# A change to a kernel

A Trainium2 kernel in raw Bass. Each change is traced through the code before it is run; then its result is given, and at the end why.

## The inputs

From the reference program:

~~~python
kernel_name = 'mk_flamingo_gated_d1_seqx_r4_5b9086'
~~~

The reference program's inputs, by name, type and shape:

~~~text
x: float32 [4, 512, 256]
ctx_1024: float32 [4, 512, 256]
g_xattn: float32 [1]
g_ffn: float32 [1]
L0_xattn_Wq: float32 [256, 256]
L0_xattn_bq: float32 [256]
L0_xattn_Wk: float32 [256, 256]
L0_xattn_bk: float32 [256]
L0_xattn_Wv: float32 [256, 256]
L0_xattn_bv: float32 [256]
L0_xattn_Wo: float32 [256, 256]
L0_xattn_bo: float32 [256]
L0_ffn_q_node_w: float32 [15, 256]
L0_ffn_q_node_b: float32 [15]
L0_ffn_q_w1: float32 [16, 256, 64]
L0_ffn_q_b1: float32 [16, 64]
L0_ffn_q_w2: float32 [16, 64, 256]
L0_ffn_q_b2: float32 [16, 256]
L0_ffn_k_node_w: float32 [15, 256]
L0_ffn_k_node_b: float32 [15]
L0_ffn_k_w1: float32 [16, 256, 64]
L0_ffn_k_b1: float32 [16, 64]
L0_ffn_k_w2: float32 [16, 64, 256]
L0_ffn_k_b2: float32 [16, 256]
L0_ffn_v_node_w: float32 [15, 256]
L0_ffn_v_node_b: float32 [15]
L0_ffn_v_w1: float32 [16, 256, 64]
L0_ffn_v_b1: float32 [16, 64]
L0_ffn_v_w2: float32 [16, 64, 256]
L0_ffn_v_b2: float32 [16, 256]
~~~

## The kernel

This version passes the check below. Parts that the changes do not touch are left out, as marked.

~~~python
import concourse.bass as bass
from concourse import mybir
from contextlib import ExitStack
F32 = mybir.dt.float32
BF16 = mybir.dt.bfloat16
I32 = mybir.dt.int32
ALU = mybir.AluOpType
ACT = mybir.ActivationFunctionType
AX = mybir.AxisListType
P = 128
B, S, D = 4, 512, 256
H, HD = 16, 16
TB = S // P
T = B * TB
KT = D // P
HG = 4
NG = H // HG
STRIP = 32
VW = HD + 1
VROW = H * VW + STRIP - VW
LEAVES, HID, DEPTH = 16, 64, 4
NODES = LEAVES - 1
SETS = 3
SLOTS = T + LEAVES - 1
NT = SETS * SLOTS
PAIRS = (SLOTS + 1) // 2
NP = SETS * PAIRS
LOADS = T // 2
GXR = 4
YSR = 4
EPS = 1e-5
MASKED = -1e30
Q_PARTS = [0, 0, 0, 1, 1, 2]
K_PARTS = [0, 1, 2, 0, 1, 0]
ROWS = HD * len(Q_PARTS)
ROWS_MAX = ROWS + 3
WIDTH = [S - P * j for j in range(TB)]
START = [sum(WIDTH[:j]) for j in range(TB)]
SEEN = sum(WIDTH)
MAX_UNITS = [(0, [0, 1, 2, 3]), (1, [0, 1]), (1, [2, 3])] + [(i, [h]) for i in (2, 3) for h in range(HG)]
EXP_UNITS = [(j, [h]) for j in (0, 1) for h in range(HG)] + [(2, [0, 1]), (2, [2, 3]), (3, [0, 1, 2, 3])]
NU = len(MAX_UNITS)
assert NU == len(EXP_UNITS)
MAX_BANKS, EXP_BANKS = 2, 3
PV_LAG = 3
LOAD_LEAD = 3
WARM = {0: 10, 1: 6}
MAX_FROM = 8
LN_STEPS = 21
LN_AT, X2T_AT, NODE_AT = 1, 30, 35
XT_AT, CT_AT, Q_AT, K_AT = 2, 6, 11, 18
def build(nc, x, ctxt, g_x, g_f, wq, bq, wk, bk, wv, bv, wo, bo, trees, out):
# ... lines 53 to 55 left out
    parts_dram = nc.dram_tensor("parts_dram", (B, 2, 3, D, S), BF16, kind="Internal").ap()
    xs_dram = [nc.dram_tensor(f"xs_dram{s}", (B * S, D), F32, kind="Internal").ap() for s in range(SETS)]
    ys_dram = [nc.dram_tensor(f"ys_dram{s}", (SLOTS * P, D), F32, kind="Internal").ap() for s in range(SETS)]
    stack = ExitStack()
    with stack:
        def sb(name, shape, dt=F32):
            return stack.enter_context(nc.sbuf_tensor(name, shape, dt))
        def pb(name, shape, dt=F32):
            return stack.enter_context(nc.psum_tensor(name, shape, dt))
        def sem(name):
            return stack.enter_context(nc.semaphore(name))
        X = sb("X", [P, T, D])
        XS = sb("XS", [P, T, D])
        XT = sb("XT", [P, KT, S])
        CT = sb("CT", [P, KT, S])
        WQT = sb("WQT", [P, KT, D])
        WKT = sb("WKT", [P, KT, D])
        WVT = sb("WVT", [P, KT, D])
        WOT = sb("WOT", [P, KT, D])
        NODET = sb("NODET", [P, KT, SETS * NODES])
        B1T = sb("B1T", [2 * HID, SETS * LEAVES])
        Q32 = sb("Q32", [P, 4, S])
        PARTS = sb("PARTS", [P, 4, 3, S], BF16)
        QK = sb("QK", [P, 2, 2, H * S], BF16)
        VA = sb("VA", [P, 2, TB, VROW])
        PT = sb("PT", [P, 2, HG, SEEN])
        AT = sb("AT", [P, NG, S])
        OT = sb("OT", [P, 2, S])
        ident = sb("ident", [P, P])
        identb = sb("identb", [P, P], BF16)
# ... lines 86 to 88 left out
        onesb = sb("onesb", [P, P], BF16)
# ... lines 90 to 96 left out
        tg = sb("tg", [P, 2])
        stats = sb("stats", [P, T, 6])
# ... lines 99 to 102 left out
        MX = sb("MX", [P, 2, NG, TB, HG])
        MR = sb("MR", [P, 2, TB, H])
        MP = sb("MP", [P, TB, 3, H], BF16)
        MT = sb("MT", [3 * H, S], BF16)
        SC = sb("SC", [P, T, SETS * NODES])
        POSI = sb("POSI", [P, T * SETS], I32)
        LEAFI = MX[:, :, :, :, :].rearrange("p n g t h -> p (n g t h)").bitcast(I32)[:, 0:NT]
        CX = [XS[:, TB * (B - 1):TB * B, :]] * (B - 1) + [Q32[:, 0:2, :].rearrange("p c (t d) -> p (c t) d", d=D)]
        pt0 = PT[:, 0, :, :].rearrange("p h s -> p (h s)")
        pt1 = PT[:, 1, :, :].rearrange("p h s -> p (h s)")
        RAW = [pt0[:, KT * D * n:KT * D * (n + 1)].rearrange("p (a d) -> p a d", a=KT) for n in range(4)]
        RAWN = pt1[0:SETS * NODES, 0:D]
        RAWB1 = pt1[0:SETS * LEAVES, D:D + 2 * HID]
        AOT = AT[:, 0:KT, :]
        AO = AT[:, KT:2 * KT, :].rearrange("p c (t d) -> p (c t) d", d=D)
        W1 = QK[:, 0, :, :].rearrange("p a n -> p (a n)").bitcast(F32)[:, 0:SETS * LEAVES * 2 * HID]
        W2 = [QK[:, 1, 0, :].bitcast(F32), QK[:, 1, 1, :].bitcast(F32), pt0[:, 0:LEAVES * D]]
        used = [0]
        def carve(region, cols, dt=F32):
            words = cols * (2 if dt == BF16 else 4) // 4
            used[0] += words
            part = region[:, used[0] - words:used[0]]
            return part if dt == F32 else part.bitcast(dt)
        vaf = VA[:, :, :, :].rearrange("p a t c -> p (a t c)")
        atf = AT[:, :, :].rearrange("p g s -> p (g s)")
        def va(n, t):
            return VA[:, n, t, 0:H * VW].rearrange("p (h c) -> p h c", c=VW)
        TS = T * SETS
        GO = carve(vaf, TS * NODES + 0, BF16).rearrange("p (n k) -> p n k", k=NODES)
        LV = [carve(vaf, TS * 2 ** d, BF16).rearrange("p (n k) -> p n k", k=2 ** d) for d in (1, 2, 3, 4)]
        ONE16 = carve(vaf, LEAVES)
        TOT = carve(vaf, SETS * LEAVES)
        CEND = carve(vaf, SETS * LEAVES)
        BEG = carve(vaf, SETS * LEAVES)
        POSF = carve(vaf, TS)
        ENDS = carve(vaf, SETS * LEAVES)
        LEAFOF = carve(vaf, TS)
        LEAFF = carve(vaf, SETS * SLOTS)
        assert used[0] <= vaf.shape[1] and SLOTS % 2
        used[0] = 0
        CUM = [carve(atf, TS * LEAVES, BF16) for _ in range(2)]
        RK = carve(atf, TS * LEAVES)
        used[0] = 0
        GX = Q32[:, :, :].rearrange("p c s -> p (c s)").rearrange("p (n k d) -> p n k d", n=GXR, k=2)
        GXS = XT[:, :, :].rearrange("p k s -> p (k s)").rearrange("p (n k a c) -> p n k a c", n=2, k=2, a=2)
        GXT = carve(pt1, T * D)
        W1S = carve(pt1, 2 * 2 * 2 * HID).rearrange("p (n k d) -> p n k d", n=2, k=2)
        HT = carve(pt1, 2 * 2 * P).rearrange("p (n k d) -> p n k d", n=2, k=2)
        assert used[0] <= pt1.shape[1]
        used[0] = 0
        partsf = PARTS[:, :, :, :].rearrange("p c n s -> p (c n s)").bitcast(F32)
        LEQ = carve(partsf, SETS * SLOTS * LEAVES, BF16)
        POSY = carve(partsf, TS, I32)
        YS = carve(partsf, YSR * 2 * D).rearrange("p (n k d) -> p n k d", n=YSR, k=2)
        YQ = [region[:, 0:T // 2 * D].rearrange("p (t d) -> p t d", d=D) for region in (vaf, atf)]
        YV = QK[:, 1, 0, :].bitcast(F32).rearrange("p (t d) -> p t d", t=T)
        def y_rows(s, t):
            return (YQ[t // (T // 2)][:, t % (T // 2), :], XS[:, t, :], YV[:, t, :])[s]
        YT = [XT, CT]
        PR = Q32[:, 0:2, :]
        PRT = Q32[:, 2:4, :]
# ... lines 164 to 167 left out
        ps_exp = pb("ps_exp", [P, EXP_BANKS, 512])
        ps_max = pb("ps_max", [P, MAX_BANKS, 512])
        ps_pv = pb("ps_pv", [P, 512])
        ps_a = pb("ps_a", [P, 512])
        ps_d = pb("ps_d", [P, 512])
        def ps_y(i):
            return ps_a if i % 2 == 0 else ps_d
        def ps_prt(n):
            return ps_pv[:, :] if n % 2 == 0 else ps_exp[:, 2, :]
# ... lines 177 to 188 left out
        a_full, a_free = sem("a_full"), sem("a_free")
        d_full, d_free = sem("d_full"), sem("d_free")
        xn_ready = sem("xn_ready")
        chain_dve, chain_act, chain_pool = sem("chain_dve"), sem("chain_act"), sem("chain_pool")
        parts_ready = sem("parts_ready")
# ... lines 194 to 198 left out
        exp_full, exp_free = sem("exp_full"), sem("exp_free")
# ... lines 200 to 205 left out
        sel_ready, rank_full, pos_ready, leaf_ready, pos_y_ready = (
            sem(n) for n in ("sel_ready", "rank_full", "pos_ready", "leaf_ready", "pos_y_ready"))
# ... lines 208 to 215 left out
        def front(b, names):
            return [(bank, (name, b, m)) for name in names for m, bank in enumerate("dd" if name == "v" else "ad")]
        def back(b):
            return [("a", ("aot", b, 0)), ("d", ("aot", b, 1)), ("d", ("o", b, 0)), ("d", ("o", b, 1))]
        def scores(b):
            return [("a", ("x2t", b, 0)), ("d", ("x2t", b, 1)), ("d", ("n", b, 0))]
        uses = [("a", ("w", 0)), ("d", ("w", 1)), ("a", ("w", 2)), ("d", ("w", 3)),
# ... lines 223 to 241 left out
        turn = {}
# ... lines 243 to 246 left out
        filled = dict(a=a_full, d=d_full)
        bank_of = {what: bank for bank, what in uses}
        scratch = dict(a=ps_a, d=ps_d)
        def maxima_due(n):
            return max(0, min(NU * NG, (n + 1 - MAX_FROM) * NU * NG // (NU * NG - MAX_FROM)))
        def claim(pe, what):
            if turn[what]:
                pe.wait_ge(emptied[bank_of[what]], turn[what])
            return scratch[bank_of[what]]
        def slots(p):
            first = SLOTS * (p // PAIRS) + 2 * (p % PAIRS)
            return [first] if p % PAIRS == PAIRS - 1 else [first, first + 1]
        def turned_at(u):
            s, n = divmod(u, LOADS)
            return n if s == 0 else PAIRS * (s - 1) + LOADS + 5 + n
# ... lines 262 to 265 left out
        def rows(p):
            first = 2 * P * (p % PAIRS)
            return slice(first, first + P * len(slots(p)))
        block = stack.enter_context(nc.Block())
        @block.sync
        def _(sp):
# ... lines 272 to 283 left out
            def bounce_out(b):
                for c in range(4):
                    sp.wait_ge(parts_ready, 4 * b + c + 1)
                    sp.dma_start(parts_dram[b, c // 2, :, P * (c % 2):P * (c % 2 + 1), :].rearrange("n p s -> p n s"),
                                 PARTS[:, c, :, :]).then_inc(parts_out[c // 2], 16)
            def bounce_in(b):
                if b >= 2:
                    sp.wait_ge(exp_full, NU * NG * (b - 1))
                for s, used in enumerate((Q_PARTS, K_PARTS)):
                    sp.wait_ge(parts_out[s], 32 * (b + 1))
                    for g, n in enumerate(used):
                        sp.dma_start(QK[g:ROWS:len(used), b % 2, s, :].rearrange("p (h s) -> p h s", h=H),
                                     parts_dram[b, s, n].rearrange("(h p) s -> p h s", p=HD)).then_inc(qk_in[b % 2], 16)
            def load_ctx(b):
                sp.wait_ge(a_full, turn["ct", b - 1, 0] + 1)
                sp.wait_ge(d_full, turn["ct", b - 1, 1] + 1)
                if b == B - 1:
                    sp.wait_ge(parts_ready, 4 * b)
                sp.dma_start(CX[b], cr[b]).then_inc(c_in[b], 16)
            def load_minus_max(b):
                sp.wait_ge(a_free, turn["m", b] + 1)
                for n in range(3):
                    sp.dma_start(QK[ROWS + n:ROWS + n + 1, b % 2, 0, :].rearrange("p (h s) -> p h s", h=H),
                                 MT[H * n:H * (n + 1), :]).then_inc(mt_in[b % 2], 16)
# ... lines 308 to 314 left out
            for b in range(B):
# ... lines 316 to 323 left out
                if b == B - 2:
                    sp.wait_ge(exp_full, NU * NG * (B - 1))
                    for s in range(SETS):
                        sp.dma_start(W1[:, LEAVES * 2 * HID * s:LEAVES * 2 * HID * (s + 1)].rearrange("p (l n) -> p l n", l=LEAVES),
                                     trees[s][2].rearrange("l (p j) h -> p l (j h)", j=2)).then_inc(w1_in, 16)
            for s in range(SETS):
                if s == 0:
                    sp.wait_ge(exp_full, NU * NG * B)
                if s == 2:
                    sp.wait_ge(pv_done, TB * NG * B)
                sp.dma_start(W2[s][0:HID, :].rearrange("p (l d) -> p l d", l=LEAVES),
                             trees[s][4].rearrange("l h d -> h l d")).then_inc(w2_in[s], 16)
                sp.dma_start(W2[s][HID:HID + 1, :], trees[s][5].rearrange("(a l) d -> a (l d)", a=1)).then_inc(w2_in[s], 16)
            for i in range(NP + GXR + 1):
                for u in loads.get(i, []):
                    s, n = divmod(u, LOADS)
                    if u == 0:
                        sp.wait_ge(leaf_ready, 1)
                    sp.wait_ge(xs_out[s], 16 * T)
                    if u >= GXR:
                        sp.wait_ge(xt_full, u - GXR + 1)
# ... lines 345 to 358 left out
        def _(pool):
            links = 0
            def link(ins):
                nonlocal links
                links += 1
                ins.then_inc(chain_pool, 1)
                pool.wait_ge(chain_pool, links)
            made = 0
            def const(ins):
                nonlocal made
                made += 1
                ins.then_inc(consts, 1)
                pool.wait_ge(consts, made)
# ... lines 372 to 390 left out
            def split(b):
                for c in range(4):
                    bank, what = ("a", "d")[c % 2], (("q", "k")[c // 2], b, c % 2)
                    pool.wait_ge(emptied[bank], turn[what] + 1)
                    link(nc.gpsimd.tensor_tensor(Q32[:, c, :], Q32[:, c, :], PARTS[:, c, 0, :], ALU.subtract))
                    link(nc.gpsimd.tensor_copy(PARTS[:, c, 1, :], Q32[:, c, :]))
                    nc.gpsimd.tensor_tensor(PARTS[:, c, 2, :], Q32[:, c, :], PARTS[:, c, 1, :],
                                            ALU.subtract).then_inc(parts_ready, 1)
                    pool.wait_ge(parts_ready, 4 * b + c + 1)
            split(0)
            split(1)
            pool.wait_ge(small_in, 16 * SMALLS)
            pool.wait_ge(tanh_done, 1)
            nc.gpsimd.tensor_scalar(bob[:, :], bob[:, :], tg[:, 0:1], None, ALU.mult).then_inc(bob_ready, 1)
            pool.wait_ge(bob_ready, 1)
            for b in range(B):
                pool.wait_ge(xn_ready, XN1_TURN(b))
                xb = X[:, TB * b:TB * (b + 1), :]
                nc.gpsimd.tensor_tensor(xb, xb, bob[:, :].unsqueeze(1).to_broadcast([P, TB, D]), ALU.add).then_inc(xb_ready, 1)
                if b + 2 < B:
                    split(b + 2)
            pool.wait_ge(xn_ready, XN2_TURN(B - 1))
            pool.wait_ge(pos_ready, 1)
            for s in range(SETS):
                for t in range(T):
                    c = t * SETS + s
                    if s:
                        ahead = t // 2 - 2 if s == 1 else 10 + 3 * t // 4
                        if ahead > 0:
                            pool.wait_ge(h_full, ahead)
                    nc.gpsimd.indirect_dma_start(
                        out=xs_dram[s][:, :], out_offset=bass.IndirectOffsetOnAxis(ap=POSI[:, c:c + 1], axis=0),
                        in_=XS[:, t, :], in_offset=None).then_inc(xs_out[s], 16)
            for s in range(SETS):
                if s == 0:
                    pool.wait_ge(pos_y_ready, 1)
                for n in range(YSR):
                    pool.wait_ge(y_out[n], 16 * len(range(n, PAIRS * (s + 1), YSR)))
                for t in range(T):
                    c = t * SETS + s
                    if s < SETS - 1:
                        pool.wait_ge(y_full, min(PAIRS * (s + 1) + 4 + t, NP - 1))
                    nc.gpsimd.indirect_dma_start(
                        out=y_rows(s, t), out_offset=None, in_=ys_dram[s][:, :],
# ... lines 435 to 437 left out
        def _(act):
# ... lines 439 to 441 left out
            def small(dst, src):
                act.dma_start(dst, src).then_inc(small_in, 16)
# ... lines 444 to 454 left out
            def evac(what, dst, src, func=ACT.Copy, **kw):
                act.wait_ge(a_full, turn[what] + 1)
                nc.scalar.activation(dst, src, func, **kw).then_inc(a_free, 1)
# ... lines 458 to 463 left out
            def evac_parts(what, c, s):
                act.wait_ge(a_full, turn[what] + 1)
                nc.scalar.activation(Q32[:, c, :], ps_a[:, :], ACT.Identity, bias=bias[:, s, 0:1], scale=QSCALE[s])
                nc.scalar.activation(PARTS[:, c, 0, :], ps_a[:, :], ACT.Identity, bias=bias[:, s, 0:1],
                                     scale=QSCALE[s]).then_inc(a_free, 1)
            def evac_xt(b):
                if b:
                    act.wait_ge(d_full, turn["k", b - 1, 1] + 1)
                evac(("xt", b, 0), XT[:, 0, :], ps_a[:, :])
            def evac_ct(b):
                if b:
                    act.wait_ge(d_full, turn["v", b - 1, 1] + 1)
                evac(("ct", b, 0), CT[:, 0, :], ps_a[:, :])
            def evac_q(b):
                if b == 0:
                    act.wait_ge(bias_done, 1)
                else:
                    act.wait_ge(parts_ready, 4 * b)
                    act.wait_ge(parts_out[0], 32 * b)
                    act.wait_ge(parts_out[1], 32 * b)
                evac_parts(("q", b, 0), 0, 0)
            def evac_k(b):
                evac_parts(("k", b, 0), 2, 1)
            def evac_minus_max(b):
                if b:
                    act.wait_ge(mt_in[(b - 1) % 2], 48 * ((b - 1) // 2 + 1))
                evac(("m", b), MT[:, :], ps_a[0:3 * H, 0:S // 2].bitcast(BF16))
            def evac_pv(b, hg):
                grp = NG * b + hg
                act.wait_ge(pv_done, TB * (grp + 1))
                if grp >= 2:
                    act.wait_ge(d_full, turn["t", (grp - 2) // NG, (grp - 2) % NG] + 1)
                nc.scalar.activation(OT[:, grp % 2, :], ps_pv[:, :], ACT.Copy).then_inc(ot_ready, 1)
# ... lines 497 to 502 left out
            for b in range(B):
                for hg in range(NG):
# ... lines 505 to 507 left out
                    for u, (j, heads) in enumerate(EXP_UNITS):
# ... lines 509 to 511 left out
                        nc.scalar.activation(
                            PT[:, grp % 2, heads[0]:heads[-1] + 1, START[j]:START[j] + w],
                            ps_exp[:, k % EXP_BANKS, 0:w * len(heads)].rearrange("p (h s) -> p h s", h=len(heads)),
                            ACT.Exp).then_inc(exp_free, 1)
                        if hg and u == PV_LAG:
                            evac_pv(b, hg - 1)
# ... lines 518 to 529 left out
                if b + 1 < B:
                    evac_minus_max(b + 1)
                if b:
                    act.wait_ge(d_full, turn["o", b - 1, 1] + 1)
                evac(("aot", b, 0), AOT[:, 0, :], ps_a[:, :])
            evac(("x2t", B - 1, 0), XT[:, 0, :], ps_a[:, :])
            act.wait_ge(leaf_ready, 1)
            for i in range(NP + 1):
                if i in turns:
# ... lines 539 to 577 left out
        def _(pe):
            pe.wait_ge(consts, 2)
            def transposes(what, srcs, idn=ident, dt=F32):
                ps = claim(pe, what)
                ps = ps[:, :] if dt == F32 else ps[:, :].bitcast(dt)
                at = 0
                for src in srcs:
                    k, m = src.shape[0], src.shape[1]
                    last = nc.tensor.transpose(ps[0:m, at:at + k], src, idn[0:k, 0:k])
                    at += k
                last.then_inc(filled[bank_of[what]], 1)
# ... lines 589 to 594 left out
            def turn_x(b):
                pe.wait_ge(xn_ready, XN1_TURN(b))
                for k in range(KT):
                    transposes(("xt", b, k), [XS[:, TB * b + t, P * k:P * (k + 1)] for t in range(TB)])
            def turn_ctx(b):
                pe.wait_ge(c_in[b], 16)
                for k in range(KT):
                    transposes(("ct", b, k), [CX[b][:, t, P * k:P * (k + 1)] for t in range(TB)])
            def project(b, nm, wt, src, what):
                for m in range(KT):
                    ps = claim(pe, (nm, b, m))
                    if m == 0:
                        pe.wait_ge(a_free, turn[what, b, 0] + 1)
                        pe.wait_ge(d_free, turn[what, b, 1] + 1)
                    for k in range(KT):
                        last = nc.tensor.matmul(ps[:, :], wt[:, k, P * m:P * (m + 1)], src[:, k, :],
                                                start=(k == 0), stop=(k == KT - 1))
                    last.then_inc(filled[bank_of[nm, b, m]], 1)
            def project_q(b):
                project(b, "q", WQT, XT, "xt")
            def project_k(b):
                project(b, "k", WKT, CT, "ct")
            def project_v(b):
                for u in range(2):
                    ps = claim(pe, ("v", b, u))
                    for t in range(2):
                        for k in range(KT):
                            last = nc.tensor.matmul(ps[:, D * t:D * (t + 1)],
                                                    CT[:, k, P * (2 * u + t):P * (2 * u + t + 1)], WVT[:, k, :],
                                                    start=(k == 0), stop=(k == KT - 1))
                    last.then_inc(d_full, 1)
            def q_of(b, h, rows, lo, hi):
                return QK[0:rows, b % 2, 0, S * h + lo:S * h + hi]
            def k_of(b, h, rows, lo, hi):
                return QK[0:rows, b % 2, 1, S * h + lo:S * h + hi]
# ... lines 630 to 665 left out
            def pv(b, hg, j):
                grp = NG * b + hg
                if hg == 0 and j == 0:
                    pe.wait_ge(d_free, turn["v", b, 1] + 1)
                if j == 0 and grp:
                    pe.wait_ge(ot_ready, grp)
                last = max(u for u, (jj, _) in enumerate(EXP_UNITS) if jj == j)
                pe.wait_ge(exp_free, NU * grp + last + 1)
                for h in range(HG):
                    last = nc.tensor.matmul(ps_pv[STRIP * h:STRIP * (h + 1), P * j:S],
# ... lines 676 to 679 left out
            def minus_max(b):
                pe.wait_ge(mp_ready, b + 1)
                transposes(("m", b), [MP[:, t, :, :].rearrange("p n h -> p (n h)") for t in range(TB)], identb, BF16)
            def by_token(b, hg):
                pe.wait_ge(ot_ready, NG * b + hg + 1)
                transposes(("t", b, hg), [OT[:, (NG * b + hg) % 2, P * j:P * (j + 1)] for j in range(TB)])
            def back_pe(b):
                pe.wait_ge(d_free, turn["t", b, NG - 1] + 1)
                for k in range(KT):
                    transposes(("aot", b, k), [AO[:, t, P * k:P * (k + 1)] for t in range(TB)])
                for u in range(2):
                    ps = claim(pe, ("o", b, u))
                    if u == 0:
                        pe.wait_ge(a_free, turn["aot", b, 0] + 1)
                        pe.wait_ge(d_free, turn["aot", b, 1] + 1)
                    for t in range(2):
                        for k in range(KT):
                            last = nc.tensor.matmul(ps[:, D * t:D * (t + 1)],
                                                    AOT[:, k, P * (2 * u + t):P * (2 * u + t + 1)], WOT[:, k, :],
                                                    start=(k == 0), stop=(k == KT - 1))
                    last.then_inc(d_full, 1)
            def second_norm_pe(b):
                pe.wait_ge(xn_ready, XN2_TURN(b))
                for k in range(KT):
                    transposes(("x2t", b, k), [XS[:, TB * b + t, P * k:P * (k + 1)] for t in range(TB)])
            def node_scores_pe(b):
                ps = claim(pe, ("n", b, 0))
                pe.wait_ge(a_free, turn["x2t", b, 0] + 1)
                pe.wait_ge(d_free, turn["x2t", b, 1] + 1)
                w = SETS * NODES
                for t in range(TB):
                    for k in range(KT):
                        last = nc.tensor.matmul(ps[:, w * t:w * (t + 1)], XT[:, k, P * t:P * (t + 1)], NODET[:, k, :],
                                                start=(k == 0), stop=(k == KT - 1))
                last.then_inc(d_full, 1)
            for b in range(2):
                turn_x(b)
# ... lines 717 to 755 left out
                if b + 2 < B:
                    project_v(b + 2)
                back_pe(b)
            second_norm_pe(B - 1)
            node_scores_pe(B - 1)
            pe.wait_ge(sel_ready, 1)
            w = SETS * LEAVES
            sel, cum = LV[3].rearrange("p n k -> p (n k)"), CUM[1]
            for half in range(2):
                ps = ps_exp[:, half, 0:T // 2 * w]
                nc.tensor.matmul(ps, trib[:, :], sel[:, T // 2 * w * half:T // 2 * w * (half + 1)], start=True,
                                 stop=False, skip_group_check=True)
                lo = w if half == 0 else 0
                nc.tensor.matmul(ps[:, lo:T // 2 * w], onesb[:, :],
                                 cum[:, T // 2 * w * half + lo - w:T // 2 * w * (half + 1) - w], start=False,
                                 stop=True, skip_group_check=True)
            nc.tensor.matmul(ps_exp[:, 2, 0:w], onesb[:, :], cum[:, w * (T - 1):w * T], start=True,
                             stop=True).then_inc(rank_full, 1)
            pe.wait_ge(w1_in, 48)
            pe.wait_ge(leaf_ready, 1)
            leaf = {}
            for i in range(NP + 2):
# ... lines 778 to 860 left out
        def _(dve):
            links = 0
            def link(ins):
                nonlocal links
                links += 1
                ins.then_inc(chain_dve, 1)
                dve.wait_ge(chain_dve, links)
# ... lines 868 to 892 left out
            def normed(n):
                return nc.vector.tensor_scalar(XS[:, n, :], X[:, n, :], mv[:, n, 0:1], y0[:, n:n + 1],
                                               ALU.subtract, ALU.mult)
            def second_norm(b, step):
                if step < LN_STEPS:
                    row_stats(TB * b, TB * (b + 1), step)
                elif step < LN_STEPS + TB:
                    ins = normed(TB * b + step - LN_STEPS)
                    if step == LN_STEPS + TB - 1:
                        ins.then_inc(xn_ready, 1)
            def norm_in(b):
                if b == B - 1:
                    dve.wait_ge(a_full, turn["ct", b - 1, 0] + 1)
                    dve.wait_ge(d_full, turn["ct", b - 1, 1] + 1)
                for t in range(TB):
                    last = normed(TB * b + t)
                last.then_inc(xn_ready, 1)
            def evac(what, fn):
                dve.wait_ge(d_full, turn[what] + 1)
                fn().then_inc(d_free, 1)
            def copy(dst, src):
                return lambda: nc.vector.tensor_copy(dst, src)
            wide = ps_d[:, :].rearrange("p (a s) -> p a s", a=KT)
            def evac_parts(what, c, s):
                dve.wait_ge(d_full, turn[what] + 1)
                for dst in (Q32[:, c, :], PARTS[:, c, 0, :]):
                    last = nc.vector.tensor_scalar(dst, ps_d[:, :], QSCALE[s], bias[:, s, 1:2], ALU.mult, ALU.add)
                last.then_inc(d_free, 1)
            def evac_xt(b):
                evac(("xt", b, 1), copy(XT[:, 1, :], ps_d[:, :]))
            def evac_ct(b):
                evac(("ct", b, 1), copy(CT[:, 1, :], ps_d[:, :]))
            def evac_q(b):
                if b:
                    dve.wait_ge(parts_ready, 4 * b)
                    dve.wait_ge(parts_out[0], 32 * b)
                    dve.wait_ge(parts_out[1], 32 * b)
                evac_parts(("q", b, 1), 1, 0)
            def evac_k(b):
                evac_parts(("k", b, 1), 3, 1)
            def evac_v(b):
                if b >= 2:
                    dve.wait_ge(pv_done, TB * NG * (b - 1))
                for u in range(2):
                    dve.wait_ge(d_full, turn["v", b, u] + 1)
                    for t in range(2):
                        last = nc.vector.tensor_tensor(va(b % 2, 2 * u + t)[:, :, 0:HD],
                                                       ps_d[:, D * t:D * (t + 1)].rearrange("p (h c) -> p h c", h=H),
                                                       bvb[:, :].rearrange("p (h c) -> p h c", h=H), ALU.add)
                    last.then_inc(d_free, 1)
            def take_max(b, n):
                hg, (i, heads) = n // NU, MAX_UNITS[n % NU]
                k = NU * NG * b + n
                dve.wait_ge(max_full, k + 1)
                w = P * (i + 1)
                nc.vector.tensor_reduce(MX[:, b % 2, hg, i, heads[0]:heads[-1] + 1],
                                        ps_max[:, k % MAX_BANKS, 0:w * len(heads)].rearrange("p (h s) -> p h s", h=len(heads)),
                                        AX.X, ALU.max).then_inc(max_free, 1)
            def split_max(b):
                dve.wait_ge(max_free, NU * NG * (b + 1))
                if b:
                    dve.wait_ge(a_full, turn["m", b - 1] + 1)
                mx = MX[:, b % 2, :, :, :].rearrange("p g t h -> p t g h")
                r = [MR[:, n, :, :].rearrange("p t (g h) -> p t g h", g=NG) for n in range(2)]
                m = [MP[:, :, n, :].rearrange("p t (g h) -> p t g h", g=NG) for n in range(3)]
                for t in range(TB):
                    last = nc.vector.tensor_scalar(r[0][:, t], mx[:, t], -1.0, None, ALU.mult)
                link(last)
                link(nc.vector.tensor_copy(MP[:, :, 0, :], MR[:, 0, :, :]))
                link(nc.vector.tensor_tensor(MR[:, 1, :, :], MR[:, 0, :, :], MP[:, :, 0, :], ALU.subtract))
                link(nc.vector.tensor_copy(MP[:, :, 1, :], MR[:, 1, :, :]))
                nc.vector.tensor_tensor(MP[:, :, 2, :], MR[:, 1, :, :], MP[:, :, 1, :],
                                        ALU.subtract).then_inc(mp_ready, 1)
            def normalise(b, hg):
                if hg == 0 and b:
                    dve.wait_ge(a_full, turn["aot", b - 1, 0] + 1)
                    dve.wait_ge(d_full, turn["aot", b - 1, 1] + 1)
                dve.wait_ge(d_full, turn["t", b, hg] + 1)
                o = ps_d[:, :].rearrange("p (n c) -> p n c", c=STRIP)
                link(nc.vector.reciprocal(rden[:, :], o[:, :, HD]))
                nc.vector.tensor_tensor(
                    AO[:, :, HG * HD * hg:HG * HD * (hg + 1)].rearrange("p t (h c) -> p t h c", c=HD),
                    o[:, :, 0:HD].rearrange("p (t h) c -> p t h c", h=HG),
                    rden[:, :].rearrange("p (t h) -> p t h", h=HG).unsqueeze(3).to_broadcast([P, TB, HG, HD]),
                    ALU.mult).then_inc(d_free, 1)
            def evac_back(b):
                dve.wait_ge(tanh_done, 1)
                evac(("aot", b, 1), copy(AOT[:, 1, :], ps_d[:, :]))
                dve.wait_ge(xb_ready, b + 1)
                xb = X[:, TB * b:TB * (b + 1), :]
                for u in range(2):
                    evac(("o", b, u), lambda: nc.vector.scalar_tensor_tensor(
                        out=xb[:, 2 * u:2 * u + 2, :], in0=wide, scalar=tg[:, 0:1], in1=xb[:, 2 * u:2 * u + 2, :],
                        op0=ALU.mult, op1=ALU.add))
                dve.wait_ge(d_free, turn["o", b, 1] + 1)
            def evac_scores(b):
                w = SETS * NODES
                dve.wait_ge(d_full, turn["n", b, 0] + 1)
                for t in range(TB):
                    last = nc.vector.tensor_tensor(SC[:, TB * b + t, :], ps_d[:, w * t:w * (t + 1)], nbb[:, :], ALU.add)
                last.then_inc(d_free, 1)
            dve.wait_ge(x_in[0], 16)
            for step in range(LN_STEPS):
                row_stats(0, TB, step)
            norm_in(0)
            dve.wait_ge(bias_in, 32)
            nc.vector.tensor_scalar(bias[:, 0, :], bias[:, 0, :], QSCALE[0], None, ALU.mult).then_inc(bias_done, 1)
            dve.wait_ge(bias_done, 1)
            dve.wait_ge(small_in, 16 * SMALLS)
# ... lines 1002 to 1019 left out
            for k in range(NU * NG):
                take_max(0, k)
            split_max(0)
            for b in range(B):
                if b + 2 < B:
                    norm_in(b + 2)
                for k in range(NU * NG + PV_LAG):
# ... lines 1027 to 1044 left out
                            evac(("x2t", b - 1, 1), copy(XT[:, 1, :], ps_d[:, :]))
                        if k == NODE_AT + 2:
                            evac_scores(b - 1)
                if b + 1 < B:
                    split_max(b + 1)
                normalise(b, NG - 1)
                if b + 2 < B:
                    evac_v(b + 2)
                evac_back(b)
            for step in range(LN_STEPS + TB):
                second_norm(B - 1, step)
            evac(("x2t", B - 1, 1), copy(XT[:, 1, :], ps_d[:, :]))
            evac_scores(B - 1)
            def fin_row(r):
                dve.wait_ge(o_full, r + 1)
                nc.vector.scalar_tensor_tensor(out=X[:, r, :], in0=ps_y(r)[:, 0:D], scalar=rd[:, r % 2, 1:2],
                                               in1=X[:, r, :], op0=ALU.mult, op1=ALU.add).then_inc(out_ready, 1)
            link(nc.vector.memset(ONE16, 1.0))
            link(nc.vector.memset(HT[HID:HID + 1, :, :, :], 1.0))
            go = SC[:, :, :].rearrange("p t n -> p (t n)")
            link(nc.vector.tensor_scalar(GO.rearrange("p n k -> p (n k)"), go, 0.0, None, ALU.is_ge))
            link(nc.vector.tensor_copy(LV[0][:, :, 1], GO[:, :, 0]))
            link(nc.vector.tensor_scalar(LV[0][:, :, 0], GO[:, :, 0], -1.0, 1.0, ALU.mult, ALU.add))
            for d in range(1, DEPTH):
                child = LV[d].rearrange("p n (k c) -> p n k c", c=2)
                link(nc.vector.tensor_tensor(child[:, :, :, 1], LV[d - 1], GO[:, :, 2 ** d - 1:2 ** (d + 1) - 1], ALU.mult))
                link(nc.vector.tensor_tensor(child[:, :, :, 0], LV[d - 1], child[:, :, :, 1], ALU.subtract))
            sel = LV[3].rearrange("p n k -> p (n k)")
            w = SETS * LEAVES
            src = sel
            for d in range(DEPTH):
                dst, m = CUM[d % 2], w * 2 ** d
                nc.vector.tensor_copy(dst[:, 0:m], src[:, 0:m])
                last = nc.vector.tensor_tensor(dst[:, m:], src[:, m:], src[:, 0:T * w - m], ALU.add)
                if d == DEPTH - 1:
                    last.then_inc(sel_ready, 1)
                else:
                    link(last)
                src = dst
            dve.wait_ge(rank_full, 1)
            link(nc.vector.tensor_copy(TOT, ps_exp[:, 2, 0:w]))
            for s in range(SETS):
                lo, hi = LEAVES * s, LEAVES * (s + 1)
                last = nc.vector.tensor_tensor_scan(CEND[:, lo:hi], ONE16, TOT[:, lo:hi], 0.0, ALU.mult, ALU.add)
            link(last)
            link(nc.vector.tensor_tensor(BEG, CEND, TOT, ALU.subtract))
            for half in range(2):
                last = nc.vector.scalar_tensor_tensor(
                    out=RK.rearrange("p (t n) -> p t n", t=T)[:, T // 2 * half:T // 2 * (half + 1), :],
                    in0=BEG.unsqueeze(1).to_broadcast([P, T // 2, w]), scalar=1.0,
                    in1=ps_exp[:, half, 0:T // 2 * w].rearrange("p (t n) -> p t n", n=w), op0=ALU.mult, op1=ALU.add)
            link(last)
            link(nc.vector.tensor_tensor(RK, RK, sel, ALU.mult))
            link(nc.vector.tensor_reduce(POSF, RK.rearrange("p (n k) -> p n k", k=LEAVES), AX.X, ALU.add))
            nc.vector.tensor_copy(POSI[:, :], POSF).then_inc(pos_ready, 1)
            leaf_row = iota_row[:, 0:LEAVES]
            link(nc.vector.tensor_scalar(LEAFOF[:, 0:LEAVES], leaf_row, 1.0 / P, None, ALU.add))
            for s in range(SETS):
# ... lines 1103 to 1113 left out
            nc.vector.scalar_tensor_tensor(
                out=LEAFI.rearrange("p (s n) -> p s n", s=SETS),
                in0=iota_row[:, 0:SLOTS].unsqueeze(1).to_broadcast([P, SETS, SLOTS]), scalar=1.0 - T,
                in1=LEAFF.rearrange("p (s n) -> p s n", s=SETS), op0=ALU.add, op1=ALU.max).then_inc(leaf_ready, 1)
            link(nc.vector.tensor_tensor(RK.rearrange("p (n k) -> p n k", k=LEAVES), LV[3],
                                         leaf_row.unsqueeze(1).to_broadcast([P, TS, LEAVES]), ALU.mult))
# ... lines 1120 to 1124 left out
            def leaves_of(i):
                return [nc.vector.value_load(LEAFI[0:1, j:j + 1], min_val=max(0, j % SLOTS - T + 1),
                                             max_val=min(LEAVES - 1, j % SLOTS)) for j in slots(i)]
# ... lines 1128 to 1173 left out
QSCALE = [HD ** -0.5, 1.0]
SMALLS = 4 + 3
def XN1_TURN(b):
    return [1, 2, 3, 4][b]
def XN2_TURN(b):
    return [5, 6, 7, 8][b]
_INS = (["x", "ctx_1024", "g_xattn", "g_ffn"]
        + [f"L0_xattn_{n}" for n in ("Wq", "bq", "Wk", "bk", "Wv", "bv", "Wo", "bo")]
        + [f"L0_ffn_{t}_{n}" for t in "qkv" for n in ("node_w", "node_b", "w1", "b1", "w2", "b2")])
def kernel(**inputs):
# ... lines 1184 to 1189 left out
    for name in _INS:
        a = _np.ascontiguousarray(inputs[name])
        arrays[f"in_{name}_dram"] = a
        args.append(nc.dram_tensor(f"in_{name}_dram", a.shape, _mybir.dt.from_np(a.dtype), kind="ExternalInput").ap())
    out = nc.dram_tensor("out_dram", (B, S, D), _mybir.dt.float32, kind="ExternalOutput").ap()
# ... lines 1195 to 1199 left out
~~~

## The check

Each version is built for the chip and then run in the instruction-level simulator with its race detector on. The run must end, and the outputs must be finite and agree with the reference within bounds. A version can fail by a data race, a semaphore race, a deadlock, NaN or inf, wrong values, a read of memory that it has not written, or a refusal by the build. The simulator fills memory that was never written with NaN and refuses most reads of bytes that still belong to an earlier tile.

## Change 1, to the kernel above

~~~diff
--- before.py
+++ after.py
@@ -46,7 +46,8 @@
 LOAD_LEAD = 3
 WARM = {0: 10, 1: 6}
 MAX_FROM = 8
-LN_STEPS = 21
+LN_STEPS = 17
+ROUTE_STEPS = 9
 LN_AT, X2T_AT, NODE_AT = 1, 30, 35
 XT_AT, CT_AT, Q_AT, K_AT = 2, 6, 11, 18
 def build(nc, x, ctxt, g_x, g_f, wq, bq, wk, bk, wv, bv, wo, bo, trees, out):
@@ -128,8 +129,11 @@
         def va(n, t):
             return VA[:, n, t, 0:H * VW].rearrange("p (h c) -> p h c", c=VW)
         TS = T * SETS
-        GO = carve(vaf, TS * NODES + 0, BF16).rearrange("p (n k) -> p n k", k=NODES)
-        LV = [carve(vaf, TS * 2 ** d, BF16).rearrange("p (n k) -> p n k", k=2 ** d) for d in (1, 2, 3, 4)]
+        q32f = Q32[:, :, :].rearrange("p c s -> p (c s)")
+        GO = carve(q32f, TS * NODES, BF16).rearrange("p (n k) -> p n k", k=NODES)
+        LV = [carve(q32f, TS * 2 ** d, BF16).rearrange("p (n k) -> p n k", k=2 ** d) for d in (1, 2, 3, 4)]
+        CUM = carve(q32f, TS * LEAVES, BF16)
+        used[0] = 0
         ONE16 = carve(vaf, LEAVES)
         TOT = carve(vaf, SETS * LEAVES)
         CEND = carve(vaf, SETS * LEAVES)
@@ -140,7 +144,6 @@
         LEAFF = carve(vaf, SETS * SLOTS)
         assert used[0] <= vaf.shape[1] and SLOTS % 2
         used[0] = 0
-        CUM = [carve(atf, TS * LEAVES, BF16) for _ in range(2)]
         RK = carve(atf, TS * LEAVES)
         used[0] = 0
         GX = Q32[:, :, :].rearrange("p c s -> p (c s)").rearrange("p (n k d) -> p n k d", n=GXR, k=2)
@@ -216,7 +219,7 @@
         def front(b, names):
             return [(bank, (name, b, m)) for name in names for m, bank in enumerate("dd" if name == "v" else "ad")]
         def back(b):
-            return [("a", ("aot", b, 0)), ("d", ("aot", b, 1)), ("d", ("o", b, 0)), ("d", ("o", b, 1))]
+            return [("a", ("aot", b, 0)), ("d", ("aot", b, 1)), ("d", ("o", b, 0)), ("a", ("o", b, 1))]
         def scores(b):
             return [("a", ("x2t", b, 0)), ("d", ("x2t", b, 1)), ("d", ("n", b, 0))]
         uses = [("a", ("w", 0)), ("d", ("w", 1)), ("a", ("w", 2)), ("d", ("w", 3)),
@@ -338,7 +341,7 @@
                 for u in loads.get(i, []):
                     s, n = divmod(u, LOADS)
                     if u == 0:
-                        sp.wait_ge(leaf_ready, 1)
+                        sp.wait_ge(pos_y_ready, 1)
                     sp.wait_ge(xs_out[s], 16 * T)
                     if u >= GXR:
                         sp.wait_ge(xt_full, u - GXR + 1)
@@ -410,8 +413,8 @@
                 if b + 2 < B:
                     split(b + 2)
             pool.wait_ge(xn_ready, XN2_TURN(B - 1))
-            pool.wait_ge(pos_ready, 1)
             for s in range(SETS):
+                pool.wait_ge(pos_ready, 1 if s == 0 else 2)
                 for t in range(T):
                     c = t * SETS + s
                     if s:
@@ -530,7 +533,7 @@
                 if b + 1 < B:
                     evac_minus_max(b + 1)
                 if b:
-                    act.wait_ge(d_full, turn["o", b - 1, 1] + 1)
+                    act.wait_ge(a_full, turn["o", b - 1, 1] + 1)
                 evac(("aot", b, 0), AOT[:, 0, :], ps_a[:, :])
             evac(("x2t", B - 1, 0), XT[:, 0, :], ps_a[:, :])
             act.wait_ge(leaf_ready, 1)
@@ -684,9 +687,13 @@
                 pe.wait_ge(ot_ready, NG * b + hg + 1)
                 transposes(("t", b, hg), [OT[:, (NG * b + hg) % 2, P * j:P * (j + 1)] for j in range(TB)])
             def back_pe(b):
+                if b == B - 1:
+                    hold(2)
                 pe.wait_ge(d_free, turn["t", b, NG - 1] + 1)
                 for k in range(KT):
                     transposes(("aot", b, k), [AO[:, t, P * k:P * (k + 1)] for t in range(TB)])
+                if b == B - 1:
+                    hold(3)
                 for u in range(2):
                     ps = claim(pe, ("o", b, u))
                     if u == 0:
@@ -697,7 +704,11 @@
                             last = nc.tensor.matmul(ps[:, D * t:D * (t + 1)],
                                                     AOT[:, k, P * (2 * u + t):P * (2 * u + t + 1)], WOT[:, k, :],
                                                     start=(k == 0), stop=(k == KT - 1))
-                    last.then_inc(d_full, 1)
+                    last.then_inc(filled[bank_of["o", b, u]], 1)
+            def hold(n):
+                for _ in range(n):
+                    nc.tensor.matmul(ps_max[:, 0, :], identb[:, :], onesb[:, :].unsqueeze(1).to_broadcast([P, TB, P]),
+                                     start=True, stop=True)
             def second_norm_pe(b):
                 pe.wait_ge(xn_ready, XN2_TURN(b))
                 for k in range(KT):
@@ -756,20 +767,26 @@
                 if b + 2 < B:
                     project_v(b + 2)
                 back_pe(b)
-            second_norm_pe(B - 1)
-            node_scores_pe(B - 1)
-            pe.wait_ge(sel_ready, 1)
             w = SETS * LEAVES
-            sel, cum = LV[3].rearrange("p n k -> p (n k)"), CUM[1]
-            for half in range(2):
+            sel = LV[3].rearrange("p n k -> p (n k)")
+            def rank(half):
                 ps = ps_exp[:, half, 0:T // 2 * w]
                 nc.tensor.matmul(ps, trib[:, :], sel[:, T // 2 * w * half:T // 2 * w * (half + 1)], start=True,
                                  stop=False, skip_group_check=True)
                 lo = w if half == 0 else 0
                 nc.tensor.matmul(ps[:, lo:T // 2 * w], onesb[:, :],
-                                 cum[:, T // 2 * w * half + lo - w:T // 2 * w * (half + 1) - w], start=False,
+                                 CUM[:, T // 2 * w * half + lo - w:T // 2 * w * (half + 1) - w], start=False,
                                  stop=True, skip_group_check=True)
-            nc.tensor.matmul(ps_exp[:, 2, 0:w], onesb[:, :], cum[:, w * (T - 1):w * T], start=True,
+            pe.wait_ge(sel_ready, 1)
+            pe.wait_ge(exp_free, NU * NG * B)
+            rank(0)
+            hold(18)
+            second_norm_pe(B - 1)
+            hold(2)
+            node_scores_pe(B - 1)
+            pe.wait_ge(sel_ready, 2)
+            rank(1)
+            nc.tensor.matmul(ps_exp[:, 2, 0:w], onesb[:, :], CUM[:, w * (T - 1):w * T], start=True,
                              stop=True).then_inc(rank_full, 1)
             pe.wait_ge(w1_in, 48)
             pe.wait_ge(leaf_ready, 1)
@@ -978,13 +995,21 @@
             def evac_back(b):
                 dve.wait_ge(tanh_done, 1)
                 evac(("aot", b, 1), copy(AOT[:, 1, :], ps_d[:, :]))
+                if b == B - 1:
+                    nc.vector.memset(ONE16, 1.0)
+                    link(nc.vector.memset(HT[HID:HID + 1, :, :, :], 1.0))
                 dve.wait_ge(xb_ready, b + 1)
-                xb = X[:, TB * b:TB * (b + 1), :]
-                for u in range(2):
-                    evac(("o", b, u), lambda: nc.vector.scalar_tensor_tensor(
-                        out=xb[:, 2 * u:2 * u + 2, :], in0=wide, scalar=tg[:, 0:1], in1=xb[:, 2 * u:2 * u + 2, :],
-                        op0=ALU.mult, op1=ALU.add))
-                dve.wait_ge(d_free, turn["o", b, 1] + 1)
+                for u, (ps, full, free) in enumerate(((ps_d, d_full, d_free), (ps_a, a_full, a_free))):
+                    pair = X[:, TB * b + 2 * u:TB * b + 2 * u + 2, :]
+                    dve.wait_ge(full, turn["o", b, u] + 1)
+                    nc.vector.scalar_tensor_tensor(
+                        out=pair, in0=ps[:, :].rearrange("p (a s) -> p a s", a=KT), scalar=tg[:, 0:1], in1=pair,
+                        op0=ALU.mult, op1=ALU.add).then_inc(free, 1)
+                    dve.wait_ge(free, turn["o", b, u] + 1)
+                    if b == B - 1:
+                        for t in range(TB * b + 2 * u, TB * b + 2 * u + 2):
+                            last = nc.vector.bn_stats(stats[:, t, :], X[:, t, :])
+                        link(last)
             def evac_scores(b):
                 w = SETS * NODES
                 dve.wait_ge(d_full, turn["n", b, 0] + 1)
@@ -1020,6 +1045,42 @@
             for k in range(NU * NG):
                 take_max(0, k)
             split_max(0)
+            w = SETS * LEAVES
+            sel = LV[3].rearrange("p n k -> p (n k)")
+            def route(first, last, step):
+                lo, hi = SETS * first, SETS * last
+                if step == 0:
+                    dve.wait_ge(d_free, turn["n", last // TB - 1, 0] + 1)
+                    if first == 0:
+                        dve.wait_ge(parts_ready, 4 * B)
+                    link(nc.vector.tensor_scalar(GO[:, lo:hi, :].rearrange("p n k -> p (n k)"),
+                                                 SC[:, first:last, :].rearrange("p t n -> p (t n)"), 0.0, None, ALU.is_ge))
+                elif step == 1:
+                    link(nc.vector.tensor_copy(LV[0][:, lo:hi, 1], GO[:, lo:hi, 0]))
+                elif step == 2:
+                    link(nc.vector.tensor_scalar(LV[0][:, lo:hi, 0], GO[:, lo:hi, 0], -1.0, 1.0, ALU.mult, ALU.add))
+                elif step < ROUTE_STEPS:
+                    d, c = (step - 1) // 2, step % 2
+                    child = LV[d][:, lo:hi, :].rearrange("p n (k c) -> p n k c", c=2)
+                    if c:
+                        link(nc.vector.tensor_tensor(child[:, :, :, 1], LV[d - 1][:, lo:hi, :],
+                                                     GO[:, lo:hi, 2 ** d - 1:2 ** (d + 1) - 1], ALU.mult))
+                    else:
+                        link(nc.vector.tensor_tensor(child[:, :, :, 0], LV[d - 1][:, lo:hi, :], child[:, :, :, 1],
+                                                     ALU.subtract))
+                elif step < ROUTE_STEPS + last - first:
+                    t = first + step - ROUTE_STEPS
+                    if t == 0:
+                        ins = nc.vector.tensor_copy(CUM[:, 0:w], sel[:, 0:w])
+                    else:
+                        ins = nc.vector.tensor_tensor(CUM[:, w * t:w * (t + 1)], CUM[:, w * (t - 1):w * t],
+                                                      sel[:, w * t:w * (t + 1)], ALU.add)
+                    if t == last - 1:
+                        ins.then_inc(sel_ready, 1)
+                        if last < T:
+                            dve.wait_ge(sel_ready, 1)
+                    else:
+                        link(ins)
             for b in range(B):
                 if b + 2 < B:
                     norm_in(b + 2)
@@ -1045,42 +1106,25 @@
                             evac(("x2t", b - 1, 1), copy(XT[:, 1, :], ps_d[:, :]))
                         if k == NODE_AT + 2:
                             evac_scores(b - 1)
+                    if b == B - 1 and k > NODE_AT + 2:
+                        for step in range(3):
+                            route(0, T - TB, 3 * (k - NODE_AT - 3) + step)
                 if b + 1 < B:
                     split_max(b + 1)
                 normalise(b, NG - 1)
                 if b + 2 < B:
                     evac_v(b + 2)
                 evac_back(b)
-            for step in range(LN_STEPS + TB):
+            for step in range(1, LN_STEPS + TB):
                 second_norm(B - 1, step)
             evac(("x2t", B - 1, 1), copy(XT[:, 1, :], ps_d[:, :]))
             evac_scores(B - 1)
+            for step in range(ROUTE_STEPS + TB):
+                route(T - TB, T, step)
             def fin_row(r):
                 dve.wait_ge(o_full, r + 1)
                 nc.vector.scalar_tensor_tensor(out=X[:, r, :], in0=ps_y(r)[:, 0:D], scalar=rd[:, r % 2, 1:2],
                                                in1=X[:, r, :], op0=ALU.mult, op1=ALU.add).then_inc(out_ready, 1)
-            link(nc.vector.memset(ONE16, 1.0))
-            link(nc.vector.memset(HT[HID:HID + 1, :, :, :], 1.0))
-            go = SC[:, :, :].rearrange("p t n -> p (t n)")
-            link(nc.vector.tensor_scalar(GO.rearrange("p n k -> p (n k)"), go, 0.0, None, ALU.is_ge))
-            link(nc.vector.tensor_copy(LV[0][:, :, 1], GO[:, :, 0]))
-            link(nc.vector.tensor_scalar(LV[0][:, :, 0], GO[:, :, 0], -1.0, 1.0, ALU.mult, ALU.add))
-            for d in range(1, DEPTH):
-                child = LV[d].rearrange("p n (k c) -> p n k c", c=2)
-                link(nc.vector.tensor_tensor(child[:, :, :, 1], LV[d - 1], GO[:, :, 2 ** d - 1:2 ** (d + 1) - 1], ALU.mult))
-                link(nc.vector.tensor_tensor(child[:, :, :, 0], LV[d - 1], child[:, :, :, 1], ALU.subtract))
-            sel = LV[3].rearrange("p n k -> p (n k)")
-            w = SETS * LEAVES
-            src = sel
-            for d in range(DEPTH):
-                dst, m = CUM[d % 2], w * 2 ** d
-                nc.vector.tensor_copy(dst[:, 0:m], src[:, 0:m])
-                last = nc.vector.tensor_tensor(dst[:, m:], src[:, m:], src[:, 0:T * w - m], ALU.add)
-                if d == DEPTH - 1:
-                    last.then_inc(sel_ready, 1)
-                else:
-                    link(last)
-                src = dst
             dve.wait_ge(rank_full, 1)
             link(nc.vector.tensor_copy(TOT, ps_exp[:, 2, 0:w]))
             for s in range(SETS):
@@ -1088,15 +1132,21 @@
                 last = nc.vector.tensor_tensor_scan(CEND[:, lo:hi], ONE16, TOT[:, lo:hi], 0.0, ALU.mult, ALU.add)
             link(last)
             link(nc.vector.tensor_tensor(BEG, CEND, TOT, ALU.subtract))
-            for half in range(2):
-                last = nc.vector.scalar_tensor_tensor(
-                    out=RK.rearrange("p (t n) -> p t n", t=T)[:, T // 2 * half:T // 2 * (half + 1), :],
-                    in0=BEG.unsqueeze(1).to_broadcast([P, T // 2, w]), scalar=1.0,
-                    in1=ps_exp[:, half, 0:T // 2 * w].rearrange("p (t n) -> p t n", n=w), op0=ALU.mult, op1=ALU.add)
-            link(last)
-            link(nc.vector.tensor_tensor(RK, RK, sel, ALU.mult))
-            link(nc.vector.tensor_reduce(POSF, RK.rearrange("p (n k) -> p n k", k=LEAVES), AX.X, ALU.add))
-            nc.vector.tensor_copy(POSI[:, :], POSF).then_inc(pos_ready, 1)
+            rank4 = RK.rearrange("p (t s k) -> p t s k", t=T, s=SETS)
+            sel4 = LV[3].rearrange("p (t s) k -> p t s k", s=SETS)
+            posf, posi = (v.rearrange("p (t s) -> p t s", s=SETS) for v in (POSF, POSI[:, :]))
+            for lo, hi in ((0, 1), (1, SETS)):
+                first = BEG.rearrange("p (s k) -> p s k", s=SETS)[:, lo:hi, :]
+                for half in range(2):
+                    at = slice(T // 2 * half, T // 2 * (half + 1))
+                    last = nc.vector.scalar_tensor_tensor(
+                        out=rank4[:, at, lo:hi, :], in0=first.unsqueeze(1).to_broadcast([P, T // 2, hi - lo, LEAVES]),
+                        scalar=1.0, op0=ALU.mult, op1=ALU.add,
+                        in1=ps_exp[:, half, 0:T // 2 * w].rearrange("p (t s k) -> p t s k", t=T // 2, s=SETS)[:, :, lo:hi, :])
+                link(last)
+                link(nc.vector.tensor_tensor(rank4[:, :, lo:hi, :], rank4[:, :, lo:hi, :], sel4[:, :, lo:hi, :], ALU.mult))
+                link(nc.vector.tensor_reduce(posf[:, :, lo:hi], rank4[:, :, lo:hi, :], AX.X, ALU.add))
+                nc.vector.tensor_copy(posi[:, :, lo:hi], posf[:, :, lo:hi]).then_inc(pos_ready, 1)
             leaf_row = iota_row[:, 0:LEAVES]
             link(nc.vector.tensor_scalar(LEAFOF[:, 0:LEAVES], leaf_row, 1.0 / P, None, ALU.add))
             for s in range(SETS):
~~~

### Trace

1. Hunks in order.
- `LN_STEPS` 21 → 17 and new `ROUTE_STEPS = 9`.
- GO, LV and a single CUM are carved from Q32. ONE16 and its followers start at vaf word 0, and RK starts at atf word 0.
- `("o", b, 1)` goes to bank a.
- SP's first load waits on pos_y_ready.
- Pool waits pos_ready 1, then 2.
- ACT waits a_full for o.
- PE gets `hold` matmuls into ps_max bank 0, a per-bank increment in back_pe, and a split rank.
- DVE's evac_back reads ps_d and then ps_a, with early memsets and bn_stats for b=3.
- `route` replaces the block after the loop. The last second norm starts at step 1. Positions are made for set 0, then for sets 1 and 2.

2. Space. TS = 48. GO is 720 bf16 = 360 words. LV is 48+96+192+384 = 720 words. CUM is 384 words. The sum 1464 fits q32f's 2048 words. `used[0] = 0` follows, so vaf restarts at 0 and atf holds RK alone, 768 words. Everything fits.

3. Is Q32 free when route starts writing? Step 0 of `route(0, 12)` does `dve.wait_ge(parts_ready, 4 * B)` = 16. The 16th increment sits on the last op of split(3), which reads Q32[:, 3]. Earlier Q32 uses (the CX[3] load, its transposes, evac_parts for batch 3) all come before that split. The next writer is the GX load, and SP now waits `pos_y_ready`. The last printed LV[3] read is the RK multiply before the left-out lines 1120 to 1124, which precede or carry that increment. That is why the SP wait moved; leaf_ready would have been too early. pos_y_ready is later than leaf_ready on the same engine, so nothing is lost.

4. Do all routing steps run? NU = 1+2+8 = 11, so k runs 0..46. `k > NODE_AT + 2` gives k = 38..46, nine trips of three: steps 0..26. Needed: 9 + 12 = 21 steps, ending at k=44. evac_scores(2) runs at k=37, and step 0 waits d_free for n(2). The tail `route(12, 16)` runs steps 0..12 after evac_scores(3), waiting d_free for n(3).

5. Tree arithmetic. Steps 3/4 give d=1 (c=1, then c=0), 5/6 give d=2, 7/8 give d=3. Child 1 comes before child 0, as the subtract needs. For d=3, GO[7:15] has 8 nodes against LV[2]'s 8. CUM tile 0 is a copy; tile t is CUM[t-1] + sel[t], an inclusive sum of at most 16, exact in bf16. Tile 12 reads tile 11, whose completion is held by `dve.wait_ge(sel_ready, 1)`. Values equal the old doubling scan.

6. Rank reads. rank(0) reads sel tiles 0..7 and CUM tiles 0..6, all ready at sel_ready 1. DVE writes tiles 12..15 later, and they are disjoint. rank(1) reads sel 8..15 and CUM 7..14 after sel_ready 2. Each uses its own bank, 384 columns, and its first matmul has start. Bank 0 of ps_exp must survive until DVE reads it: between are holds (ps_max) and a/d work. `pe.wait_ge(exp_free, NU * NG * B)` orders ACT's last reads before the overwrite.

7. Could `hold` collide with DVE on ps_max bank 0? DVE's last take_max(3) precedes split_max(3), which ends in mp_ready = 4, and PE's minus_max(3) waits `mp_ready, b + 1`. back_pe(3) is later. Nothing reads the hold results. onesb is written in left-out lines. The printed Pool body between split(0) and the scatters shows no such write, so it comes before split(0) or before DVE's main loop, both ahead of back_pe(3) through parts_ready or mp_ready. Operands are bf16 SBUF into 512 fp32, one bank.

8. Bank a with two evacuating engines. a_free is now raised by ACT and by DVE. Can the two swap? claim makes PE wait a_free ≥ turn before each fill, and each evacuation waits for its own fill, so increments are one at a time. Fill o(b,1) follows aot(b,0) in PE order and in the list. `last.then_inc(filled[bank_of["o", b, u]], 1)` and DVE's `(ps_a, a_full, a_free)` match. The ACT guard for overwriting AOT[:, 0] was moved to a_full, whose increment is on the last WOT matmul. A hidden wait that still names d_full for o(b,1) cannot be excluded; none of the printed lines has one.

9. Deadlock question: PE waits sel_ready 1 before second_norm_pe(3). DVE reaches that increment inside its b=3 loop, before normalise(3,3) and evac_back(3), needing n(2), split(3) and, for normalise(3,2) at k=39, t(3,2), which PE issues before its sel_ready wait. DVE then needs t(3,3), aot and o, which PE issues before its sel_ready wait. No cycle.

10. Early memsets. ONE16 is VA[:, 0, 0, 0:16], last read by pv of batch 2. HT occupies words 4608..5119 of pt1 (size 5120), last read by pv of group 15. DVE has passed normalise(3,3), which waits d_full for t(3,3); that transpose waits ot_ready 16, after pv_done. Both regions are dead by then. The chain link on the second memset covers the first, on DVE's strict FIFO.

11. bn_stats for b=3 reads X[:, t] after `dve.wait_ge(free, turn["o", b, u] + 1)`, so the update has landed, and the pair's last bn_stats is linked. u=0 covers tiles 12, 13 and u=1 covers 14, 15. Starting at step 1 assumes row_stats step 0 is exactly the bn_stats; that body is partly left out.

12. LN_STEPS = 17 drops four steps of row_stats, unseen. Four steps is the size of one refinement iteration of a reciprocal square root, but the printed lines do not prove that. normed reads y0 after the last step. No printed line makes step 17 to 20 indispensable.

13. Positions. For (0,1), then (1,3): out, in0 and in1 have shape [P, 8, n, 16]. The s and k dimensions are adjacent with step 16 and 1, so each pattern is no richer than 8 by 16n. normalise already uses three free dims on tensor_tensor; printed scalar_tensor_tensor uses have at most two. The Trainium skill does not give this instruction's dimension limit. PSUM supplies only one input, as required.

14. Does Pool read POSI while DVE writes it? Set 0's scatters read columns 3t after pos_ready 1, while DVE writes columns 3t+1 and 3t+2: interleaved but disjoint bytes. Sets 1 and 2 wait for 2. POSF and RK are likewise split by set. RK now lies over AOT, which PE finished before rank_full.

15. Weighing. The riskiest new access is GO/LV/CUM in Q32, closed at the front by `parts_ready, 4 * B` and at the back by SP's `pos_y_ready`. What remains open is unseen: the four dropped steps (wrong values) and the pattern rank of scalar_tensor_tensor. No printed line leads to a fault, so the forecast is that the check is passed.

Verdict before the run: it passes the check (chance of passing: 80 in 100).

### Result

The version passed the check.

## Why change 1 passed

A near version failed with a data race:

~~~text
RaceCondition: Single-core race (core 0)
READ(SC) without proper synchronization with prior op WRITE(SC) which is DVE instruction #460, but this READ is only synchronized with DVE instructions through #459.
Prior Instruction I-8785 : DVE TensorTensor wait:S[d_full]>=53 out=[dt.float32@SC_set+360:[[720, 128], [1, 45]]] in=[dt.float32@ps_d_set:[[512, 128], [1, 45]], dt.float32@nbb_set:[[45, 128], [1, 45]]] op=AluOpType.add 
[cut]
~~~

From that version to this one:

~~~diff
--- before.py
+++ after.py
@@ -1051,4 +1051,5 @@
                 lo, hi = SETS * first, SETS * last
                 if step == 0:
+                    dve.wait_ge(d_free, turn["n", last // TB - 1, 0] + 1)
                     if first == 0:
                         dve.wait_ge(parts_ready, 4 * B)
@@ -1119,5 +1120,4 @@
             evac(("x2t", B - 1, 1), copy(XT[:, 1, :], ps_d[:, :]))
             evac_scores(B - 1)
-            dve.wait_ge(d_free, turn["n", B - 1, 0] + 1)
             for step in range(ROUTE_STEPS + TB):
                 route(T - TB, T, step)
~~~

The easiest place to break is `route(0, T - TB, ...)`, whose step 0 reads tiles 0 to 11 of SC on the same engine that wrote them. `evac_scores(2)` runs at k = 37 of the b = 3 pass, and step 0 runs at k = 38. Only the add for tile 11 raises d_free, and route's step 0 waits for it: `dve.wait_ge(d_free, turn["n", last // TB - 1, 0] + 1)`, where 12 // 4 - 1 = 2. That also covers batches 0 and 1, whose increments came earlier. The tail call gets 16 // 4 - 1 = 3.

The near version lacked that line and had only the n(3) wait before the tail call. Its message names an unordered READ(SC) against DVE instruction #460, a TensorTensor that writes at SC+360, and 8 × 45 = 360 is tile 8, the first tile of batch 2. The reader is likely the `is_ge` of route step 0; the printed part does not name it.

In the kernel before the change, two linked memsets stood between the last scores and the read of `go`, and their waits on later DVE instructions supplied the order. Both memsets moved into `evac_back`.

The deciding rule comes from the message: a same-engine read-after-write on the Vector engine needs a wait or an explicit drain, and the Trainium skill's Vector engine page agrees that the DRAIN after each op does not make it safe.

On a chip. No chip run of this version is shown, and a pass in the simulator leaves that open.

The trace in hindsight. The forecast was right. Step 4 decided it: it placed `evac_scores(2)` at k=37 and noted that route step 0 waits d_free for n(2), and for n(3) in the tail. It recorded this wait as a fact, without asking what would happen to the SC read if it were absent, and step 15 ranked the Q32 carve as the riskiest access instead. The trace never listed the waits that left with the linked memsets. Step 11 says that the body of `row_stats` is partly left out, while no line of it is printed. Step 12 rested on the same left-out `row_stats`, and steps 7, 8 and 11 leaned on unprinted lines. The pass settles for the simulator the four dropped steps, the start at step 1 and the operand shapes of step 13.

To carry over. When a block is moved earlier on the Vector engine, or linked instructions in front of it are moved away, find for its first read the wait that proves the same engine's last write complete, and work out its value for every call.
